# A change to a kernel

A Trainium2 kernel in raw Bass. Each change is traced through the code before it is run; then its result is given, and at the end why.

## The inputs

From the reference program:

~~~python
kernel_name = 'mk_perceiver_d1_seqx_r2_ac9f15'
~~~

The reference program's inputs, by name, type and shape:

~~~text
x: float32 [1, 256, 2048]
ctx_4096: float32 [1, 25088, 2048]
L0_attn_Wq: float32 [2048, 64, 32]
L0_attn_bq: float32 [64, 32]
L0_attn_Wk: float32 [2048, 64, 8]
L0_attn_bk: float32 [64, 8]
L0_attn_Wv: float32 [2048, 64, 8]
L0_attn_bv: float32 [64, 8]
L0_ffn_W_base: float32 [2048, 2048]
L0_ffn_b_base: float32 [2048]
L0_ffn_W_gate: float32 [8, 2048]
L0_ffn_A: float32 [8, 16, 2048]
L0_ffn_B: float32 [8, 2048, 16]
~~~

## The kernel

This version passes the check below. Parts that the changes do not touch are left out, as marked.

~~~python
from contextlib import ExitStack
import concourse.bass as bass
from concourse import mybir
F32 = mybir.dt.float32
U32 = mybir.dt.uint32
ALU = mybir.AluOpType
ACT = mybir.ActivationFunctionType
AX = mybir.AxisListType
F32R = mybir.dt.float32r
P = 128
BANK = 512
LN_EPS = 1e-5
LOWEST = -3.0e38
RING = 2
PLAIN_BANK = 2
SCORE_BANK = 2
MID_BANK = 4
OUT_BANK = 6
def perceiver_block(nc, x, ctx, wq, bq, wk, bk, wv, bv, w_base, b_base, w_gate, lora_a, lora_b, out):
    _, TOK, DIM = x.shape
    KEYS = ctx.shape[1]
    DH, HEADS = bq.shape
    KVH = bk.shape[1]
    REP = HEADS // KVH
    EXPERTS, RANK, _ = lora_a.shape
    OUTF = w_base.shape[0]
    TT = TOK // P
    DC = DIM // P
    KB = 512
    KT = KB // P
    NB = KEYS // KB
    PIECES = 4
    QKC = DH * KVH
    ER = EXPERTS * RANK
    AG = ER + EXPERTS
    SCALE = 1.0 / float(DH) ** 0.5
    FB = OUTF // KB
    OCT = P // 8
    SQ = 32
    QR = P // SQ
    QF = DIM // QR
    RG = KB // SQ
    HALF = QF // 2
    CH = DC // 2
    RING_CH = 4
    RING_TR = 4
    assert TT == 2 and QKC == BANK and ER == P and NB * KB == KEYS and NB % 2 == 1 and DIM == PIECES * BANK
    X_GROUPS = TT * DC // 4
    G_X0 = 0
    G_PT = G_X0 + X_GROUPS
    G_X1 = G_PT + TT * NB
    G_A = G_X1 + X_GROUPS
    G_GATE = G_A + DC // 4
    G_X2 = G_GATE + 1
    H_V = 0
    H_B = H_V + 2 * TT
    H_ATT = H_B + DC // 4
    with ExitStack() as stack:
        def sem(name):
            return stack.enter_context(nc.semaphore(name))
        cursor = [(nc.sbuf_base + 63) // 64 * 64]
        def room(size):
            at = cursor[0]
            cursor[0] += (size + 31) // 32 * 32
            assert cursor[0] <= nc.sbuf_usable_end
            return at
        def put(at, name, shape, dt=F32):
            return nc.alloc_sbuf_tensor_at(name, shape, dt, offset=at)
        def sb(name, shape, dt=F32):
            size = 4
            for n in shape[1:]:
                size *= n
            return put(room(size), name, shape, dt)
        KIB = 1024
# ... lines 75 to 82 left out
        nat_hi = put(at_hi, "nat_hi", [P, PIECES, KT, BANK], F32R)
        nat_lo = put(at_lo, "nat_lo", [P, PIECES, KT, BANK], F32R)
# ... lines 85 to 88 left out
        pt_hi = put(at_probs + 4 * KIB, "pt_hi", [P, TT, KT, P], F32R)
        pt_lo = put(at_probs + 8 * KIB, "pt_lo", [P, TT, KT, P], F32R)
        wq_in = put(at_probs + 12 * KIB, "wq_in", [P, DIM])
        wq_out = put(at_probs + 20 * KIB, "wq_out", [P, QKC])
        acc = sb("acc", [P, TT, DIM])
# ... lines 94 to 98 left out
        x_in = put(at_hi, "x_in", [P, TT, DIM])
        x_hat0 = put(at_hi + 16 * KIB, "x_hat0", [P, TT, DIM])
        x_nat = put(at_chunk, "x_nat", [P, TT, DIM])
# ... lines 102 to 104 left out
        x_hat2 = put(at_hi, "x_hat2", [P, TT, DIM])
# ... lines 106 to 118 left out
        alpha = sb("alpha", [P, TT])
        row_sum = sb("row_sum", [P, TT])
        denom = sb("denom", [P, TT])
        denom_s = sb("denom_s", [P, TT])
        stats = sb("stats", [P, TT, 4, 6])
        mean_var = sb("mean_var", [P, TT, 2])
        var_eps = sb("var_eps", [P, TT])
        std = sb("std", [P, TT])
        ln_a = sb("ln_a", [P, TT])
        ln_b = sb("ln_b", [P, TT])
        late_at = [at_lo + 28 * KIB]
        def late(name, shape, dt=F32):
            size = 4
            for n in shape[1:]:
                size *= n
            at = late_at[0]
            late_at[0] += (size + 31) // 32 * 32
            assert late_at[0] <= at_lo + 32 * KIB
            return put(at, name, shape, dt)
# ... lines 138 to 153 left out
        ps = stack.enter_context(nc.psum_tensor("ps", [P, 8, BANK], F32))
        qk_dram = nc.dram_tensor("qk_dram", (2, TOK, KVH, DH), F32)
        wq_dram = nc.dram_tensor("wq_dram", (DIM, QKC), F32)
        x_loaded = sem("x_loaded")
        raw_loaded = [sem(f"raw_loaded{j}") for j in range(PIECES)]
        quart_loaded = [sem(f"quart_loaded{h}") for h in range(2)]
        bias_loaded = sem("bias_loaded")
# ... lines 161 to 179 left out
        var_ready = sem("var_ready")
        std_ready = sem("std_ready")
# ... lines 182 to 188 left out
        denom_ready = sem("denom_ready")
        out_ready = sem("out_ready")
        acc_updated = sem("acc_updated")
        x_again = sem("x_again")
# ... lines 193 to 207 left out
        att_back = sem("att_back")
# ... lines 209 to 217 left out
        x_dram = x[0].rearrange("(t p) d -> p t d", p=P)
# ... lines 219 to 223 left out
        class Turn:
            def __init__(self, i, step):
                self.i, self.step, self.parity = i, step, (1 + step) % 2
                self.first = isinstance(i, int) and i < 0
                self.last = isinstance(i, int) and 2 * i + 1 + step == NB - 1
            def times(self, n, plus=0):
                if isinstance(self.i, int):
                    return n * (2 * self.i + 1 + self.step) + plus
                return self.i * (2 * n) + n * (1 + self.step) + plus
        FIRST = Turn(-1, 1)
        PAIRS = (NB - 3) // 2
        REST = (Turn(PAIRS, 0), Turn(PAIRS, 1))
        def in_pairs(eng, work, start=0, end=PAIRS):
            with eng.Fori(start, end) as i:
                for step in range(2):
                    work(Turn(i, step))
        block = stack.enter_context(nc.Block())
        @block.sync
        def _(sp):
            def load_rows(j, src):
                sp.dma_start(raw[:, j % 2], src).then_inc(raw_loaded[j], 16)
            def ctx_rows(row0, j):
                return ctx[0, bass.ds(row0, KB), j * BANK:(j + 1) * BANK].rearrange("(t p) d -> p t d", p=P)
            def load_quarters(h, src):
                for a in range(QR):
                    sp.dma_start(quart[a * SQ:(a + 1) * SQ, h], src(a)).then_inc(quart_loaded[h], 16)
            def ctx_quarter(row0, h):
                return lambda a: ctx[0, bass.ds(row0, KB), a * QF + h * HALF:a * QF + (h + 1) * HALF].rearrange(
                    "(r j) x -> j r x", j=SQ)
            def load_in_chunks(to, src, a, done):
                sp.dma_start(to.rearrange("p (c a i) -> p a c i", a=QR, i=SQ)[:, a],
                             src[:, a * QF:(a + 1) * QF].rearrange("p (c i) -> p c i", i=SQ)).then_inc(done, 16)
            sp.dma_start(x_in[:], x_dram).then_inc(x_loaded, 16)
            for h in range(2):
                load_quarters(h, ctx_quarter(0, h))
            for j in range(2):
                load_rows(j, ctx_rows(0, j))
            def stream(turn, rows_src, quarter_src):
                sp.wait_ge(chunk_transposed, turn.times(DC, CH))
                load_quarters(0, quarter_src(0))
                for j in range(2):
                    sp.wait_ge(nat_ready[j], turn.times(1, 1))
                    load_rows(j + 2, ctx_rows(turn.times(KB), j + 2))
                for j in range(2):
                    sp.wait_ge(nat_ready[j + 2], turn.times(1, 1))
                    load_rows(j, rows_src(j))
                if quarter_src(1) is not None:
                    sp.wait_ge(chunk_transposed, turn.times(DC, DC))
                    load_quarters(1, quarter_src(1))
            def next_block(turn):
                row0 = turn.times(KB, KB)
                stream(turn, lambda j: ctx_rows(row0, j), lambda h: ctx_quarter(row0, h))
            next_block(FIRST)
            in_pairs(sp, next_block)
            sp.wait_ge(wq_summed, DC)
            sp.dma_start(wq_in[0:1, :], bq.rearrange("(a d) h -> a (d h)", a=1)).then_inc(bq_loaded, 16)
            next_block(REST[0])
            stream(REST[1], lambda j: wk_rows[:, 4 * j:4 * j + 4, :],
                   lambda h: (lambda a: w_quart[0, 0, a]) if h == 0 else None)
            sp.wait_ge(chunk_used, DC * NB)
            sp.dma_start(x_nat[:], x_dram).then_inc(x_again, 16)
            sp.wait_ge(chunk_transposed, DC * NB)
            for col, b_ in enumerate((bk, bv)):
                sp.dma_start(bias_kv[0:1, col * QKC:(col + 1) * QKC],
# ... lines 288 to 326 left out
        def _(pool):
# ... lines 328 to 334 left out
            def lo_piece(j, ready):
                pool.wait_ge(nat_hi_ready, ready)
                pool.tensor_tensor(nat_lo[:, j], raw[:, j % 2], nat_hi[:, j].bitcast(F32), ALU.subtract).then_inc(nat_ready[j], 1)
            def split_block(turn):
                for j in range(PIECES):
                    lo_piece(j, turn.times(PIECES, j + 1))
            split_block(FIRST)
            with pool.Fori(0, DC) as i:
# ... lines 343 to 349 left out
                pool.wait_ge(wq_stored, i * 16)
                pool.tensor_tensor(w4[:, :, 0], w4[:, :, 0], w4[:, :, 1], ALU.add).then_inc(wq_half, 1)
                pool.tensor_tensor(w4[:, :, 2], w4[:, :, 2], w4[:, :, 3], ALU.add).then_inc(wq_half, 1)
                pool.wait_ge(wq_half, i * 2 + 2)
                pool.tensor_tensor(wq_out[:], w4[:, :, 0], w4[:, :, 2], ALU.add).then_inc(wq_summed, 1)
                pool.wait_ge(wq_summed, i + 1)
                pool.dma_start(wq_dram[bass.ds(i * P, P)], wq_out[:]).then_inc(wq_stored, 16)
# ... lines 357 to 364 left out
        def _(act):
            def bank4(bank):
                return ps[:, bank, :].rearrange("p (a m) -> p a m", a=4)
            def hi_group(g, bank, dst, src):
                act.wait_ge(group_done, g + 1)
                act.copy(dst, src).then_inc(hi_drained, 1)
            def plain_group(h, dst):
                act.wait_ge(plain_done, h + 1)
                act.copy(dst, bank4(PLAIN_BANK + h % 2)).then_inc(plain_drained, 1)
            def hi_x(g0):
                for k in range(X_GROUPS):
                    hi_group(g0 + k, 0, xt_hi[:, (k % 4) * 4:(k % 4) * 4 + 4, (k // 4) * P:(k // 4 + 1) * P],
                             bank4((g0 + k) % RING))
            def hi_chunk(number, c):
                act.wait_ge(chunk_transposed, number + 1)
                if not isinstance(number, int) or number >= RING_CH:
                    act.wait_ge(chunk_used, number + 1 - RING_CH)
                act.copy(ch_hi[:, c % RING_CH, :], tr[:, c % RING_TR, :]).then_inc(chunk_hi, 1)
            def sqrt_var(n):
                act.wait_ge(var_ready, n + 1)
                act.activation(std[:, :], var_eps[:, :], ACT.Sqrt).then_inc(std_ready, 1)
            def hi_piece(j, loads, free, users):
                act.wait_ge(raw_loaded[j], loads)
                if users is not None:
                    act.wait_ge(users, free)
                act.copy(nat_hi[:, j], raw[:, j % 2]).then_inc(nat_hi_ready, 1)
            def softmax(turn):
                new, old = 1 - turn.parity, turn.parity
                for q in range(TT):
                    act.wait_ge(max_ready, turn.times(TT, q + 1 - TT))
                    act.activation(probs[:, q, :], ps[:, SCORE_BANK + TT * new + q, :], ACT.Exp,
                                   bias=neg_max[:, new, q:q + 1],
                                   accum_out=row_sum[:, q:q + 1]).then_inc(probs_ready, 1)
                    act.activation(alpha[:, q:q + 1], neg_max[:, old, q:q + 1], ACT.Exp,
                                   bias=neg_max[:, new, q:q + 1], scale=-1.0).then_inc(alpha_ready, 1)
            def probs_group(turn, q):
                hi_group(turn.times(TT, G_PT + q - TT), q, pt_hi[:, q], bank4(q))
            def row_piece(turn, j):
                hi_piece(j, turn.times(16, 16), turn.times(8, 2 * j + 2 - 8), None if turn.first else out_ready)
            def iteration(turn):
                if not turn.first:
                    softmax(turn)
                for c in range(RING_CH, DC if turn.last else DC + RING_CH):
                    hi_chunk(turn.times(DC, c), c)
                    if c in (5, 6) and not turn.first:
                        probs_group(turn, c - 5)
                    if c == 9:
                        for j in range(3):
                            row_piece(turn, j)
                    if c == 10:
                        row_piece(turn, 3)
            sqrt_var(0)
            hi_x(G_X0)
            for c in range(RING_CH):
                hi_chunk(c, c)
            iteration(FIRST)
# ... lines 421 to 424 left out
            softmax(end)
            for q in range(TT):
                probs_group(end, q)
            for j in range(PIECES):
                hi_piece(j, (NB + 1) * 16, 8 * (NB - 1) + 2 * j + 2, out_ready)
            sqrt_var(1)
            hi_x(G_X1)
            for j in range(PIECES):
                hi_piece(j, (NB + 2) * 16, j + 1, w_used)
            def copy_qk(n, w):
                act.wait_ge(qkv_done, n * TT + 1)
                src = ps[:, QKV_BANKS[n], :].rearrange("p (d g) -> p g d", g=KVH)
                act.copy(qk_nat[:, w, 0, :].rearrange("p (g d) -> p g d", g=KVH), src).then_inc(qkv_copied[True], 1)
            copy_qk(0, 1)
            for j in range(PIECES):
                hi_piece(j, (NB + 3) * 16, PIECES + j + 1, w_used)
            copy_qk(1, 0)
            act.wait_ge(qkv_done, 2 * TT + 1)
            src = ps[:, QKV_BANKS[2], :].rearrange("p (d g) -> p g d", g=KVH)
            act.copy(v_dup[:, 0, :, 0, :], src).then_inc(qkv_copied[True], 1)
            act.copy(v_dup[:, 0, :, 1, :], src).then_inc(qkv_copied[True], 1)
            for k in range(2 * TT):
                if k == 0:
                    act.wait_ge(dve_step, DVE_ONES_STEP)
                plain_group(H_V + k, v_t[:, k // 2, :, (k % 2) * 4:(k % 2) * 4 + 4].rearrange("p m g -> p g m"))
            for k in range(DC // 4):
# ... lines 451 to 453 left out
            hi_group(G_GATE, 0, ag_hi[:, :, ER:AG], ps[:, G_GATE % RING, 0:DC * EXPERTS].rearrange("p (c n) -> p c n", c=DC))
            act.wait_ge(qk_stored, 4 * 16)
            for c in range(RING_CH):
                hi_chunk(DC * NB + c, c)
            for o in range(OCT + 1):
                if o < OCT:
                    act.wait_ge(att_shifted, o + 1)
                    act.activation(att_e[:, o % 2, :], att_e[:, o % 2, :], ACT.Exp, scale=SCALE).then_inc(att_exped, 1)
                if o >= 1:
                    if o - 1 >= 4:
                        act.wait_ge(att_out, o - 4)
                    plain_group(H_ATT + o - 1, att_t[:, (o - 1) % 4])
            sqrt_var(2)
            hi_x(G_X2)
            for t in range(TT):
                act.wait_ge(gate_max, 1)
                act.activation(gate_e[:, t, :], ps[:, MID_BANK + t, ER:AG], ACT.Exp, bias=gate_m[:, t:t + 1],
                               accum_out=gate_s[:, t:t + 1]).then_inc(gate_exped, 1)
# ... lines 472 to 474 left out
        def _(dve):
            chain = [0]
            def link(ins):
                chain[0] += 1
                ins.then_inc(dve_step, 1)
                dve.wait_ge(dve_step, chain[0])
            def bank4(bank):
                return ps[:, bank, :].rearrange("p (a m) -> p a m", a=4)
            def lo_group(g, dst, src, hi):
                dve.wait_ge(hi_drained, g + 1)
                dve.tensor_tensor(dst, src, hi.bitcast(F32), ALU.subtract).then_inc(lo_drained, 1)
            def lo_x(g0):
                for k in range(X_GROUPS):
                    c, t = slice((k % 4) * 4, (k % 4) * 4 + 4), slice((k // 4) * P, (k // 4 + 1) * P)
                    lo_group(g0 + k, xt_lo[:, c, t], bank4((g0 + k) % RING), xt_hi[:, c, t])
            def layer_norm(n, src, dst):
                for t in range(TT):
                    for i in range(4):
                        last = dve.bn_stats(stats[:, t, i, :], src[:, t, i * 512:(i + 1) * 512])
                link(last)
                for t in range(TT):
                    last = dve.bn_aggr(mean_var[:, t, :], stats[:, t].rearrange("p a b -> p (a b)"))
                link(last)
                dve.tensor_scalar(var_eps[:, :], mean_var[:, :, 1], LN_EPS, None, ALU.add).then_inc(var_ready, 1)
                dve.wait_ge(std_ready, n + 1)
                link(dve.reciprocal(ln_a[:, :], std[:, :]))
                link(dve.tensor_tensor(ln_b[:, :], var_eps[:, :], ln_a[:, :], ALU.mult))
                link(dve.tensor_tensor(ln_a[:, :], ln_b[:, :], std[:, :], ALU.add))
                link(dve.tensor_scalar(ln_b[:, :], ln_a[:, :], 0.5, None, ALU.mult))
                link(dve.reciprocal(ln_a[:, :], ln_b[:, :]))
                for t in range(TT):
                    to, from_ = dst[:, t, :], src[:, t, :]
                    if n != 1:
                        to = to.rearrange("p (c a i) -> p a c i", a=QR, i=SQ)
                        from_ = from_.rearrange("p (a c i) -> p a c i", a=QR, i=SQ)
                    dve.tensor_scalar(to, from_, mean_var[:, t, 0:1], ln_a[:, t:t + 1],
                                      ALU.subtract, ALU.mult).then_inc(xhat_ready, 1)
            dve.wait_ge(x_loaded, 16)
            layer_norm(0, x_in, x_hat0)
            link(dve.memset(neg_max[:, 0, :], -LOWEST))
            link(dve.memset(neg_max[:, 1, :], -LOWEST))
            link(dve.memset(denom[:, :], 0.0))
            for t in range(TT):
                dve.memset(acc[:, t, :], 0.0).then_inc(acc_updated, 1)
            lo_x(G_X0)
            def transpose_chunk(number, c, blocks):
                if not isinstance(number, int) or number >= RING_TR:
                    dve.wait_ge(chunk_split, number + 1 - RING_TR)
                if c % CH == 0:
                    dve.wait_ge(quart_loaded[c // CH % 2], blocks)
                src = quart[:, c // CH % 2].rearrange("p r (c i) -> p c r i", i=SQ)[:, c % CH]
                dve.transpose(tr[:, c % RING_TR, :].rearrange("p (r i) -> p r i", i=SQ), src).then_inc(chunk_transposed, 1)
            def lo_chunk(number, c):
                dve.wait_ge(chunk_hi, number + 1)
                dve.tensor_tensor(ch_lo[:, c % RING_CH, :], tr[:, c % RING_TR, :], ch_hi[:, c % RING_CH, :].bitcast(F32),
                                  ALU.subtract).then_inc(chunk_split, 1)
            transpose_chunk(0, 0, 16 * QR)
            for c in range(RING_CH):
                transpose_chunk(c + 1, c + 1, 16 * QR)
                lo_chunk(c, c)
            def maxima(turn):
                new, old = 1 - turn.parity, turn.parity
                dve.wait_ge(max_ready, turn.times(TT, -TT))
                for q in range(TT):
                    if q == 0:
                        dve.wait_ge(scores_ready, turn.times(1))
                    else:
                        dve.wait_ge(chunk_used, turn.times(DC))
                    dve.tensor_reduce(blk_max[:, q:q + 1], ps[:, SCORE_BANK + TT * new + q, :], AX.X, ALU.max,
                                      negate=True).then_inc(blkmax_ready, 1)
                    dve.wait_ge(blkmax_ready, turn.times(TT, q + 1 - TT))
                    dve.tensor_tensor(neg_max[:, new, q:q + 1], neg_max[:, old, q:q + 1],
                                      blk_max[:, q:q + 1], ALU.min).then_inc(max_ready, 1)
            def update(turn):
                dve.wait_ge(acc_updated, turn.times(8, 2 - 8))
                dve.wait_ge(denom_ready, turn.times(1, -1))
                dve.wait_ge(alpha_ready, turn.times(TT))
                dve.tensor_tensor(denom_s[:, :], denom[:, :], alpha[:, :], ALU.mult).then_inc(denom_scaled, 1)
                dve.wait_ge(denom_scaled, turn.times(1))
                dve.tensor_tensor(denom[:, :], denom_s[:, :], row_sum[:, :], ALU.add).then_inc(denom_ready, 1)
                for v in range(8):
                    dc, q = v // TT, v % TT
                    piece = acc[:, q, dc * BANK:(dc + 1) * BANK]
                    dve.wait_ge(out_ready, turn.times(8, v + 1 - 8))
                    dve.scalar_tensor_tensor(piece, piece, alpha[:, q:q + 1], ps[:, OUT_BANK + v % 2, :],
                                             ALU.mult, ALU.add).then_inc(acc_updated, 1)
            def probs_group(turn, q):
                lo_group(turn.times(TT, G_PT + q - TT), pt_lo[:, q], bank4(q), pt_hi[:, q])
            def iteration(turn):
                if not turn.first:
                    maxima(turn)
                for c in range(RING_CH, DC if turn.last else DC + RING_CH):
                    if c + 1 < DC or not turn.last:
                        transpose_chunk(turn.times(DC, c + 1), c + 1,
                                        turn.times(16 * QR, 16 * QR * (2 if c + 1 >= DC else 1)))
                    lo_chunk(turn.times(DC, c), c)
                    if c in (5, 6) and not turn.first:
                        probs_group(turn, c - 5)
                    if c == 9 and not turn.first:
                        update(turn)
            iteration(FIRST)
            in_pairs(dve, iteration)
            iteration(REST[0])
# ... lines 578 to 583 left out
            maxima(end)
            for q in range(TT):
                probs_group(end, q)
            update(end)
            dve.wait_ge(denom_ready, NB)
            dve.wait_ge(acc_updated, 8 * NB + 2)
            link(dve.reciprocal(denom_s[:, :], denom[:, :]))
            dve.wait_ge(x_again, 16)
            for t in range(TT):
                last = dve.scalar_tensor_tensor(acc[:, t, :], acc[:, t, :], denom_s[:, t:t + 1], x_nat[:, t, :],
                                                ALU.mult, ALU.add)
            link(last)
            layer_norm(1, acc, x_nat)
            lo_x(G_X1)
            for n, w in enumerate((1, 0)):
                dve.wait_ge(qkv_done, n * TT + 2)
                src = ps[:, QKV_BANKS[n] + 1, :].rearrange("p (d g) -> p g d", g=KVH)
# ... lines 601 to 610 left out
                     ag_hi[:, :, ER:AG])
            dve.wait_ge(plain_done, H_V + 2 * TT)
            dve.wait_ge(qk_stored, 4 * 16)
            transpose_chunk(DC * NB, 0, 16 * QR * (NB + 1))
            for c in range(RING_CH):
                transpose_chunk(DC * NB + c + 1, c + 1, 16 * QR * (NB + 1))
                lo_chunk(DC * NB + c, c)
            def att_norm(h):
                dve.wait_ge(att_out, 8 * (h + 1))
                for j in range(2):
                    o_ps = ps[:, OUT_BANK + j, 0:32 * (KVH + 1)].rearrange("p (m n) -> p m n", n=KVH + 1)
                    dve.reciprocal(att_rs[:, j, :], o_ps[:, :, KVH]).then_inc(att_recip, 1)
                for j in range(2):
                    o_ps = ps[:, OUT_BANK + j, 0:32 * (KVH + 1)].rearrange("p (m n) -> p n m", n=KVH + 1)
                    dve.wait_ge(att_recip, 2 * h + j + 1)
                    dst = o_norm[:, :, h * 64:(h + 1) * 64].rearrange("p g (m j) -> p g m j", j=2)[:, :, :, j]
                    dve.tensor_tensor(dst, o_ps[:, 0:KVH, :], att_rs[:, j:j + 1, :].broadcast_to([P, KVH, 32]),
                                      ALU.mult).then_inc(att_normed, 1)
                dve.wait_ge(att_normed, 2 * h + 2)
            for o in range(OCT):
# ... lines 631 to 640 left out
                if o == 9:
                    att_norm(0)
            att_norm(1)
            for half in range(2):
                dve.wait_ge(att_back, half + 1)
                for t in range(TT):
                    dst = acc[:, t, :].rearrange("p (d g j) -> p d g j", g=KVH, j=REP)[:, :, 4 * half:4 * half + 4, :]
                    src = ps[:, MID_BANK + half, :].rearrange("p (g t d) -> p t d g", g=4, t=TT)[:, t]
                    last = dve.tensor_tensor(dst, dst, src.unsqueeze(3).broadcast_to([P, DH, 4, REP]), ALU.add)
            link(last)
            layer_norm(2, acc, x_hat2)
            lo_x(G_X2)
            dve.wait_ge(router_done, TT)
            dve.tensor_reduce(gate_m[:, :], ps[:, MID_BANK:MID_BANK + TT, ER:AG], AX.X, ALU.max,
                              negate=True).then_inc(gate_max, 1)
# ... lines 656 to 676 left out
            for t in range(TT):
                dve.tensor_tensor(hw[:, t, :].rearrange("p (e r) -> p e r", e=EXPERTS),
                                  ps[:, MID_BANK + t, 0:ER].rearrange("p (e r) -> p e r", e=EXPERTS),
                                  route[:, t, :].unsqueeze(2).broadcast_to([P, EXPERTS, RANK]),
                                  ALU.mult).then_inc(hw_ready, 1)
            for ob in range(FB):
                for w in range(max(DC * ob, RING_CH), DC * ob + DC):
                    if w + 1 < FB * DC:
                        transpose_chunk(DC * NB + w + 1, w + 1, 16 * QR * (NB + 1 + (w + 1) // DC))
                    lo_chunk(DC * NB + w, w)
                if ob == 0:
                    dve.wait_ge(hwt_done, 1)
                    dve.tensor_copy(hw_t[:, :, :], ps[:, PLAIN_BANK, 0:TT * P].rearrange("p (t m) -> p t m", t=TT)).then_inc(hwt_ready, 1)
                for t in range(TT):
                    piece = acc[:, t, ob * KB:(ob + 1) * KB]
                    dve.wait_ge(base_done, TT * ob + t + 1)
                    dve.tensor_tensor(piece, piece, ps[:, BASE_BANKS[ob % 2] + t, :], ALU.add).then_inc(y_ready, 1)
        @block.tensor
        def _(pe):
            def product(bank, a_hi, a_lo, b_hi, b_lo, start, stop=False):
                out_ = ps[:, bank, 0:b_hi.shape[-1]]
                pe.matmul(out_, a_hi, b_hi, start=start, stop=False)
                pe.matmul(out_, a_hi, b_lo, start=False, stop=False)
                return pe.matmul(out_, a_lo, b_hi, start=False, stop=stop)
            def group(g, bank, ins):
                if not isinstance(g, int) or g >= RING:
                    pe.wait_ge(lo_drained, g + 1 - RING)
                for a, src in enumerate(ins):
                    last = pe.transpose(ps[:, bank, a * P:(a + 1) * P], src, ident[:, :])
                last.then_inc(group_done, 1)
            def x_groups(n, g0, src):
                for k in range(X_GROUPS):
                    if k % 4 == 0:
                        pe.wait_ge(xhat_ready, TT * n + k // 4 + 1)
                    group(g0 + k, (g0 + k) % RING,
                          [src[:, k // 4, ((k % 4) * 4 + a) * P:((k % 4) * 4 + a + 1) * P] for a in range(4)])
            def x_part(part, c, t):
                return part[:, c, t * P:(t + 1) * P]
            def plain_group(h, ins):
                if h >= 2:
                    pe.wait_ge(plain_drained, h - 1)
                for a, src in enumerate(ins):
                    last = pe.transpose(ps[:, PLAIN_BANK + h % 2, a * P:(a + 1) * P], src, ident[:, :])
                last.then_inc(plain_done, 1)
            pe.wait_ge(consts, 1)
            x_groups(0, G_X0, x_hat0)
            pe.wait_ge(lo_drained, G_X0 + X_GROUPS)
            def chunk_scores(turn, c):
                pe.wait_ge(chunk_split, turn.times(DC, c + 1))
                for q in range(TT):
                    last = product(SCORE_BANK + TT * turn.parity + q, x_part(xt_hi, c, q), x_part(xt_lo, c, q),
                                   ch_hi[:, c % RING_CH, :], ch_lo[:, c % RING_CH, :], start=(c == 0), stop=(c == DC - 1))
                    if q == 0 and c == DC - 1:
                        last.then_inc(scores_ready, 1)
                last.then_inc(chunk_used, 1)
            def probs_group(turn, q):
                pe.wait_ge(probs_ready, turn.times(TT, q + 1 - TT))
                group(turn.times(TT, G_PT + q - TT), q, [probs[:, q, a * P:(a + 1) * P] for a in range(4)])
            def weighted_rows(turn):
                pe.wait_ge(lo_drained, turn.times(TT, G_PT))
                for dc in range(PIECES):
                    pe.wait_ge(nat_ready[dc], turn.times(1))
                    for q in range(TT):
                        v = TT * dc + q
                        pe.wait_ge(acc_updated, turn.times(8, v + 1 - 8))
                        for t in range(KT):
                            last = product(OUT_BANK + v % 2, pt_hi[:, q, t, :], pt_lo[:, q, t, :],
                                           nat_hi[:, dc, t, :], nat_lo[:, dc, t, :], start=(t == 0), stop=(t == KT - 1))
                        last.then_inc(out_ready, 1)
            def iteration(turn):
                for c in range(DC):
                    chunk_scores(turn, c)
                    if c in (2, 3) and not turn.first:
                        probs_group(turn, c - 2)
                    if c == 5 and not turn.first:
                        weighted_rows(turn)
# ... lines 753 to 760 left out
            x_groups(1, G_X1, x_nat)
            pe.wait_ge(lo_drained, G_X1 + X_GROUPS)
            pe.wait_ge(dve_step, DVE_BIAS_STEP)
            pe.wait_ge(bias_loaded, 2 * 16)
            bias = (bias_kv[0:1, 0:QKC], wq_out[0:1, :], bias_kv[0:1, QKC:2 * QKC])
            for n in range(3):
# ... lines 767 to 772 left out
                for c in range(DC):
                    if c % 4 == 0:
                        pe.wait_ge(nat_ready[c // 4], NB + n + 1)
                    for t in range(TT):
                        last = product(QKV_BANKS[n] + t, x_part(xt_hi, c, t), x_part(xt_lo, c, t),
# ... lines 778 to 848 left out
            for ob in range(FB):
# ... lines 850 to 854 left out
                for c in range(DC):
                    w = DC * ob + c
                    pe.wait_ge(chunk_split, DC * NB + w + 1)
                    for t in range(TT):
                        last = product(bank + t, x_part(xt_hi, c, t), x_part(xt_lo, c, t),
# ... lines 860 to 869 left out
                              start=False, stop=True).then_inc(base_done, 1)
QKV_BANKS = (4, 6, 4)
BASE_BANKS = (6, 4)
DVE_BIAS_STEP = 11
DVE_ONES_STEP = 21
_INS = ["x", "ctx_4096", "L0_attn_Wq", "L0_attn_bq", "L0_attn_Wk", "L0_attn_bk", "L0_attn_Wv", "L0_attn_bv",
        "L0_ffn_W_base", "L0_ffn_b_base", "L0_ffn_W_gate", "L0_ffn_A", "L0_ffn_B"]
def kernel(**inputs):
    import numpy as np
    import concourse.bacc as bacc
    from concourse.bass_utils import run_bass_kernel_spmd
    nc = bacc.Bacc("TRN2", target_bir_lowering=False, num_devices=1)
    arrays, args = {}, []
    for name in _INS:
        a = np.ascontiguousarray(inputs[name])
        arrays[f"in_{name}_dram"] = a
        args.append(nc.dram_tensor(f"in_{name}_dram", a.shape, mybir.dt.from_np(a.dtype), kind="ExternalInput").ap())
    out = nc.dram_tensor("out_dram", inputs["x"].shape, F32, kind="ExternalOutput").ap()
    perceiver_block(nc, *args, out)
    result = run_bass_kernel_spmd(nc, [arrays], core_ids=[0])
    return result.results[0]["out_dram"]
~~~

## The check

Each version is built for the chip and then run in the instruction-level simulator with its race detector on. The run must end, and the outputs must be finite and agree with the reference within bounds. A version can fail by a data race, a semaphore race, a deadlock, NaN or inf, wrong values, a read of memory that it has not written, or a refusal by the build. The simulator fills memory that was never written with NaN and refuses most reads of bytes that still belong to an earlier tile. The race detector takes semaphore waits and drains, with what follows from them, as order. Queue order serves between TensorE's matmuls and transposes, except in the row-tile case below; on another engine it does not order a compute instruction's write after an earlier compute instruction's read, whatever the distance. It also counts as data races, when nothing orders them, two engines on one PSUM bank and 32-partition quadrant, reads included; two matmuls from different row tiles of one tiling mode into one bank and quadrant; and two Pool instructions in which different Q7 cores both read or both write the same 16 partitions, the cores being counted from each operand's start partition. A wait on an engine's compute instruction covers its earlier compute instructions. Most reads of SBUF or PSUM bytes last written under another tensor's name are refused, padding included.

## Change 1, to the kernel above

~~~diff
--- before.py
+++ after.py
@@ -44,6 +44,7 @@
     CH = DC // 2
     RING_CH = 4
     RING_TR = 4
+    AHEAD = 3
     assert TT == 2 and QKC == BANK and ER == P and NB * KB == KEYS and NB % 2 == 1 and DIM == PIECES * BANK
     X_GROUPS = TT * DC // 4
     G_X0 = 0
@@ -52,6 +53,7 @@
     G_A = G_X1 + X_GROUPS
     G_GATE = G_A + DC // 4
     G_X2 = G_GATE + 1
+    X_START = (G_X0, G_X1, G_X2)
     H_V = 0
     H_B = H_V + 2 * TT
     H_ATT = H_B + DC // 4
@@ -226,10 +228,13 @@
                 self.i, self.step, self.parity = i, step, (1 + step) % 2
                 self.first = isinstance(i, int) and i < 0
                 self.last = isinstance(i, int) and 2 * i + 1 + step == NB - 1
+                self.over = isinstance(i, int) and 2 * i + 1 + step == NB
             def times(self, n, plus=0):
                 if isinstance(self.i, int):
                     return n * (2 * self.i + 1 + self.step) + plus
                 return self.i * (2 * n) + n * (1 + self.step) + plus
+        def piece_of(v, by_tiles):
+            return (v % PIECES, v // PIECES) if by_tiles else (v // TT, v % TT)
         FIRST = Turn(-1, 1)
         PAIRS = (NB - 3) // 2
         REST = (Turn(PAIRS, 0), Turn(PAIRS, 1))
@@ -253,7 +258,8 @@
             def load_in_chunks(to, src, a, done):
                 sp.dma_start(to.rearrange("p (c a i) -> p a c i", a=QR, i=SQ)[:, a],
                              src[:, a * QF:(a + 1) * QF].rearrange("p (c i) -> p c i", i=SQ)).then_inc(done, 16)
-            sp.dma_start(x_in[:], x_dram).then_inc(x_loaded, 16)
+            for t in range(TT):
+                sp.dma_start(x_in[:, t], x_dram[:, t]).then_inc(x_loaded, 16)
             for h in range(2):
                 load_quarters(h, ctx_quarter(0, h))
             for j in range(2):
@@ -371,8 +377,8 @@
             def plain_group(h, dst):
                 act.wait_ge(plain_done, h + 1)
                 act.copy(dst, bank4(PLAIN_BANK + h % 2)).then_inc(plain_drained, 1)
-            def hi_x(g0):
-                for k in range(X_GROUPS):
+            def hi_x_tile(g0, tile):
+                for k in range(tile * X_GROUPS // TT, (tile + 1) * X_GROUPS // TT):
                     hi_group(g0 + k, 0, xt_hi[:, (k % 4) * 4:(k % 4) * 4 + 4, (k // 4) * P:(k // 4 + 1) * P],
                              bank4((g0 + k) % RING))
             def hi_chunk(number, c):
@@ -380,9 +386,11 @@
                 if not isinstance(number, int) or number >= RING_CH:
                     act.wait_ge(chunk_used, number + 1 - RING_CH)
                 act.copy(ch_hi[:, c % RING_CH, :], tr[:, c % RING_TR, :]).then_inc(chunk_hi, 1)
-            def sqrt_var(n):
-                act.wait_ge(var_ready, n + 1)
-                act.activation(std[:, :], var_eps[:, :], ACT.Sqrt).then_inc(std_ready, 1)
+            def hi_layer_norm(n):
+                for t in range(TT):
+                    act.wait_ge(var_ready, TT * n + t + 1)
+                    act.activation(std[:, t:t + 1], var_eps[:, t:t + 1], ACT.Sqrt).then_inc(std_ready, 1)
+                    hi_x_tile(X_START[n], t)
             def hi_piece(j, loads, free, users):
                 act.wait_ge(raw_loaded[j], loads)
                 if users is not None:
@@ -401,6 +409,8 @@
                 hi_group(turn.times(TT, G_PT + q - TT), q, pt_hi[:, q], bank4(q))
             def row_piece(turn, j):
                 hi_piece(j, turn.times(16, 16), turn.times(8, 2 * j + 2 - 8), None if turn.first else out_ready)
+            ROWS = {9: (0, 1, 2), 10: (3,)}
+            FIRST_ROWS = {5: (0,), 7: (1,), 13: (2,), 17: (3,)}
             def iteration(turn):
                 if not turn.first:
                     softmax(turn)
@@ -408,13 +418,9 @@
                     hi_chunk(turn.times(DC, c), c)
                     if c in (5, 6) and not turn.first:
                         probs_group(turn, c - 5)
-                    if c == 9:
-                        for j in range(3):
-                            row_piece(turn, j)
-                    if c == 10:
-                        row_piece(turn, 3)
-            sqrt_var(0)
-            hi_x(G_X0)
+                    for j in (FIRST_ROWS if turn.first else ROWS).get(c, ()):
+                        row_piece(turn, j)
+            hi_layer_norm(0)
             for c in range(RING_CH):
                 hi_chunk(c, c)
             iteration(FIRST)
@@ -426,9 +432,8 @@
             for q in range(TT):
                 probs_group(end, q)
             for j in range(PIECES):
-                hi_piece(j, (NB + 1) * 16, 8 * (NB - 1) + 2 * j + 2, out_ready)
-            sqrt_var(1)
-            hi_x(G_X1)
+                hi_piece(j, (NB + 1) * 16, 8 * (NB - 1) + PIECES + j + 1, out_ready)
+            hi_layer_norm(1)
             for j in range(PIECES):
                 hi_piece(j, (NB + 2) * 16, j + 1, w_used)
             def copy_qk(n, w):
@@ -463,8 +468,7 @@
                     if o - 1 >= 4:
                         act.wait_ge(att_out, o - 4)
                     plain_group(H_ATT + o - 1, att_t[:, (o - 1) % 4])
-            sqrt_var(2)
-            hi_x(G_X2)
+            hi_layer_norm(2)
             for t in range(TT):
                 act.wait_ge(gate_max, 1)
                 act.activation(gate_e[:, t, :], ps[:, MID_BANK + t, ER:AG], ACT.Exp, bias=gate_m[:, t:t + 1],
@@ -483,40 +487,45 @@
             def lo_group(g, dst, src, hi):
                 dve.wait_ge(hi_drained, g + 1)
                 dve.tensor_tensor(dst, src, hi.bitcast(F32), ALU.subtract).then_inc(lo_drained, 1)
-            def lo_x(g0):
-                for k in range(X_GROUPS):
+            def lo_x_tile(g0, tile):
+                for k in range(tile * X_GROUPS // TT, (tile + 1) * X_GROUPS // TT):
                     c, t = slice((k % 4) * 4, (k % 4) * 4 + 4), slice((k // 4) * P, (k // 4 + 1) * P)
                     lo_group(g0 + k, xt_lo[:, c, t], bank4((g0 + k) % RING), xt_hi[:, c, t])
-            def layer_norm(n, src, dst):
-                for t in range(TT):
+            def layer_norm(n, src, dst, before=None):
+                def statistics(t):
+                    if before is not None:
+                        before(t)
                     for i in range(4):
                         last = dve.bn_stats(stats[:, t, i, :], src[:, t, i * 512:(i + 1) * 512])
-                link(last)
-                for t in range(TT):
-                    last = dve.bn_aggr(mean_var[:, t, :], stats[:, t].rearrange("p a b -> p (a b)"))
-                link(last)
-                dve.tensor_scalar(var_eps[:, :], mean_var[:, :, 1], LN_EPS, None, ALU.add).then_inc(var_ready, 1)
-                dve.wait_ge(std_ready, n + 1)
-                link(dve.reciprocal(ln_a[:, :], std[:, :]))
-                link(dve.tensor_tensor(ln_b[:, :], var_eps[:, :], ln_a[:, :], ALU.mult))
-                link(dve.tensor_tensor(ln_a[:, :], ln_b[:, :], std[:, :], ALU.add))
-                link(dve.tensor_scalar(ln_b[:, :], ln_a[:, :], 0.5, None, ALU.mult))
-                link(dve.reciprocal(ln_a[:, :], ln_b[:, :]))
-                for t in range(TT):
+                    link(last)
+                    link(dve.bn_aggr(mean_var[:, t, :], stats[:, t].rearrange("p a b -> p (a b)")))
+                    dve.tensor_scalar(var_eps[:, t:t + 1], mean_var[:, t, 1:2], LN_EPS, None, ALU.add).then_inc(var_ready, 1)
+                def normalise(t):
+                    inverse, other = ln_a[:, t:t + 1], ln_b[:, t:t + 1]
+                    dve.wait_ge(std_ready, TT * n + t + 1)
+                    link(dve.reciprocal(inverse, std[:, t:t + 1]))
+                    link(dve.tensor_tensor(other, var_eps[:, t:t + 1], inverse, ALU.mult))
+                    link(dve.tensor_tensor(inverse, other, std[:, t:t + 1], ALU.add))
+                    link(dve.tensor_scalar(other, inverse, 0.5, None, ALU.mult))
+                    link(dve.reciprocal(inverse, other))
                     to, from_ = dst[:, t, :], src[:, t, :]
                     if n != 1:
                         to = to.rearrange("p (c a i) -> p a c i", a=QR, i=SQ)
                         from_ = from_.rearrange("p (a c i) -> p a c i", a=QR, i=SQ)
-                    dve.tensor_scalar(to, from_, mean_var[:, t, 0:1], ln_a[:, t:t + 1],
+                    dve.tensor_scalar(to, from_, mean_var[:, t, 0:1], inverse,
                                       ALU.subtract, ALU.mult).then_inc(xhat_ready, 1)
-            dve.wait_ge(x_loaded, 16)
-            layer_norm(0, x_in, x_hat0)
+                statistics(0)
+                normalise(0)
+                statistics(1)
+                lo_x_tile(X_START[n], 0)
+                normalise(1)
+                lo_x_tile(X_START[n], 1)
+            layer_norm(0, x_in, x_hat0, lambda t: dve.wait_ge(x_loaded, 16 * (t + 1)))
             link(dve.memset(neg_max[:, 0, :], -LOWEST))
             link(dve.memset(neg_max[:, 1, :], -LOWEST))
             link(dve.memset(denom[:, :], 0.0))
             for t in range(TT):
                 dve.memset(acc[:, t, :], 0.0).then_inc(acc_updated, 1)
-            lo_x(G_X0)
             def transpose_chunk(number, c, blocks):
                 if not isinstance(number, int) or number >= RING_TR:
                     dve.wait_ge(chunk_split, number + 1 - RING_TR)
@@ -528,10 +537,13 @@
                 dve.wait_ge(chunk_hi, number + 1)
                 dve.tensor_tensor(ch_lo[:, c % RING_CH, :], tr[:, c % RING_TR, :], ch_hi[:, c % RING_CH, :].bitcast(F32),
                                   ALU.subtract).then_inc(chunk_split, 1)
-            transpose_chunk(0, 0, 16 * QR)
-            for c in range(RING_CH):
-                transpose_chunk(c + 1, c + 1, 16 * QR)
-                lo_chunk(c, c)
+            def first_chunks(number, blocks):
+                for c in range(AHEAD):
+                    transpose_chunk(number + c, c, blocks)
+                for c in range(RING_CH):
+                    lo_chunk(number + c, c)
+                    transpose_chunk(number + c + AHEAD, c + AHEAD, blocks)
+            first_chunks(0, 16 * QR)
             def maxima(turn):
                 new, old = 1 - turn.parity, turn.parity
                 dve.wait_ge(max_ready, turn.times(TT, -TT))
@@ -545,33 +557,44 @@
                     dve.wait_ge(blkmax_ready, turn.times(TT, q + 1 - TT))
                     dve.tensor_tensor(neg_max[:, new, q:q + 1], neg_max[:, old, q:q + 1],
                                       blk_max[:, q:q + 1], ALU.min).then_inc(max_ready, 1)
-            def update(turn):
+            def rescale(turn):
                 dve.wait_ge(acc_updated, turn.times(8, 2 - 8))
                 dve.wait_ge(denom_ready, turn.times(1, -1))
                 dve.wait_ge(alpha_ready, turn.times(TT))
                 dve.tensor_tensor(denom_s[:, :], denom[:, :], alpha[:, :], ALU.mult).then_inc(denom_scaled, 1)
                 dve.wait_ge(denom_scaled, turn.times(1))
                 dve.tensor_tensor(denom[:, :], denom_s[:, :], row_sum[:, :], ALU.add).then_inc(denom_ready, 1)
-                for v in range(8):
-                    dc, q = v // TT, v % TT
+            def add_pieces(turn, vs):
+                for v in vs:
+                    dc, q = piece_of(v, turn.over)
                     piece = acc[:, q, dc * BANK:(dc + 1) * BANK]
                     dve.wait_ge(out_ready, turn.times(8, v + 1 - 8))
                     dve.scalar_tensor_tensor(piece, piece, alpha[:, q:q + 1], ps[:, OUT_BANK + v % 2, :],
                                              ALU.mult, ALU.add).then_inc(acc_updated, 1)
             def probs_group(turn, q):
                 lo_group(turn.times(TT, G_PT + q - TT), pt_lo[:, q], bank4(q), pt_hi[:, q])
+            following = {4: [], 5: [7], 6: [8], 7: [9], 8: [10], 9: [11, 12]}
+            following.update({c: [c + AHEAD] for c in range(10, DC + RING_CH)})
             def iteration(turn):
+                def transposes(c):
+                    for n in following[c]:
+                        if n < DC or not turn.last:
+                            transpose_chunk(turn.times(DC, n), n, turn.times(16 * QR, 16 * QR * (2 if n >= DC else 1)))
                 if not turn.first:
                     maxima(turn)
                 for c in range(RING_CH, DC if turn.last else DC + RING_CH):
-                    if c + 1 < DC or not turn.last:
-                        transpose_chunk(turn.times(DC, c + 1), c + 1,
-                                        turn.times(16 * QR, 16 * QR * (2 if c + 1 >= DC else 1)))
                     lo_chunk(turn.times(DC, c), c)
+                    if c != 9:
+                        transposes(c)
                     if c in (5, 6) and not turn.first:
                         probs_group(turn, c - 5)
-                    if c == 9 and not turn.first:
-                        update(turn)
+                    if c == 9:
+                        if not turn.first:
+                            rescale(turn)
+                            add_pieces(turn, range(0, 3))
+                        transposes(c)
+                        if not turn.first:
+                            add_pieces(turn, range(3, 8))
             iteration(FIRST)
             in_pairs(dve, iteration)
             iteration(REST[0])
@@ -584,17 +607,17 @@
             maxima(end)
             for q in range(TT):
                 probs_group(end, q)
-            update(end)
-            dve.wait_ge(denom_ready, NB)
-            dve.wait_ge(acc_updated, 8 * NB + 2)
-            link(dve.reciprocal(denom_s[:, :], denom[:, :]))
-            dve.wait_ge(x_again, 16)
-            for t in range(TT):
-                last = dve.scalar_tensor_tensor(acc[:, t, :], acc[:, t, :], denom_s[:, t:t + 1], x_nat[:, t, :],
-                                                ALU.mult, ALU.add)
-            link(last)
-            layer_norm(1, acc, x_nat)
-            lo_x(G_X1)
+            rescale(end)
+            def x1_tile(t):
+                add_pieces(end, range(PIECES * t, PIECES * (t + 1)))
+                dve.wait_ge(acc_updated, 8 * (NB - 1) + 2 + PIECES * (t + 1))
+                if t == 0:
+                    dve.wait_ge(denom_ready, NB)
+                    link(dve.reciprocal(denom_s[:, :], denom[:, :]))
+                    dve.wait_ge(x_again, 16)
+                link(dve.scalar_tensor_tensor(acc[:, t, :], acc[:, t, :], denom_s[:, t:t + 1], x_nat[:, t, :],
+                                              ALU.mult, ALU.add))
+            layer_norm(1, acc, x_nat, x1_tile)
             for n, w in enumerate((1, 0)):
                 dve.wait_ge(qkv_done, n * TT + 2)
                 src = ps[:, QKV_BANKS[n] + 1, :].rearrange("p (d g) -> p g d", g=KVH)
@@ -611,10 +634,7 @@
                      ag_hi[:, :, ER:AG])
             dve.wait_ge(plain_done, H_V + 2 * TT)
             dve.wait_ge(qk_stored, 4 * 16)
-            transpose_chunk(DC * NB, 0, 16 * QR * (NB + 1))
-            for c in range(RING_CH):
-                transpose_chunk(DC * NB + c + 1, c + 1, 16 * QR * (NB + 1))
-                lo_chunk(DC * NB + c, c)
+            first_chunks(DC * NB, 16 * QR * (NB + 1))
             def att_norm(h):
                 dve.wait_ge(att_out, 8 * (h + 1))
                 for j in range(2):
@@ -641,15 +661,14 @@
                 if o == 9:
                     att_norm(0)
             att_norm(1)
-            for half in range(2):
-                dve.wait_ge(att_back, half + 1)
-                for t in range(TT):
+            def x2_tile(t):
+                for half in range(2):
+                    dve.wait_ge(att_back, half + 1)
                     dst = acc[:, t, :].rearrange("p (d g j) -> p d g j", g=KVH, j=REP)[:, :, 4 * half:4 * half + 4, :]
                     src = ps[:, MID_BANK + half, :].rearrange("p (g t d) -> p t d g", g=4, t=TT)[:, t]
                     last = dve.tensor_tensor(dst, dst, src.unsqueeze(3).broadcast_to([P, DH, 4, REP]), ALU.add)
-            link(last)
-            layer_norm(2, acc, x_hat2)
-            lo_x(G_X2)
+                link(last)
+            layer_norm(2, acc, x_hat2, x2_tile)
             dve.wait_ge(router_done, TT)
             dve.tensor_reduce(gate_m[:, :], ps[:, MID_BANK:MID_BANK + TT, ER:AG], AX.X, ALU.max,
                               negate=True).then_inc(gate_max, 1)
@@ -681,9 +700,9 @@
                                   ALU.mult).then_inc(hw_ready, 1)
             for ob in range(FB):
                 for w in range(max(DC * ob, RING_CH), DC * ob + DC):
-                    if w + 1 < FB * DC:
-                        transpose_chunk(DC * NB + w + 1, w + 1, 16 * QR * (NB + 1 + (w + 1) // DC))
                     lo_chunk(DC * NB + w, w)
+                    if w + AHEAD < FB * DC:
+                        transpose_chunk(DC * NB + w + AHEAD, w + AHEAD, 16 * QR * (NB + 1 + (w + AHEAD) // DC))
                 if ob == 0:
                     dve.wait_ge(hwt_done, 1)
                     dve.tensor_copy(hw_t[:, :, :], ps[:, PLAIN_BANK, 0:TT * P].rearrange("p (t m) -> p t m", t=TT)).then_inc(hwt_ready, 1)
@@ -734,15 +753,14 @@
                 group(turn.times(TT, G_PT + q - TT), q, [probs[:, q, a * P:(a + 1) * P] for a in range(4)])
             def weighted_rows(turn):
                 pe.wait_ge(lo_drained, turn.times(TT, G_PT))
-                for dc in range(PIECES):
+                for v in range(TT * PIECES):
+                    dc, q = piece_of(v, turn.over)
                     pe.wait_ge(nat_ready[dc], turn.times(1))
-                    for q in range(TT):
-                        v = TT * dc + q
-                        pe.wait_ge(acc_updated, turn.times(8, v + 1 - 8))
-                        for t in range(KT):
-                            last = product(OUT_BANK + v % 2, pt_hi[:, q, t, :], pt_lo[:, q, t, :],
-                                           nat_hi[:, dc, t, :], nat_lo[:, dc, t, :], start=(t == 0), stop=(t == KT - 1))
-                        last.then_inc(out_ready, 1)
+                    pe.wait_ge(acc_updated, turn.times(8, v + 1 - 8))
+                    for t in range(KT):
+                        last = product(OUT_BANK + v % 2, pt_hi[:, q, t, :], pt_lo[:, q, t, :],
+                                       nat_hi[:, dc, t, :], nat_lo[:, dc, t, :], start=(t == 0), stop=(t == KT - 1))
+                    last.then_inc(out_ready, 1)
             def iteration(turn):
                 for c in range(DC):
                     chunk_scores(turn, c)
@@ -870,8 +888,8 @@
                               start=False, stop=True).then_inc(base_done, 1)
 QKV_BANKS = (4, 6, 4)
 BASE_BANKS = (6, 4)
-DVE_BIAS_STEP = 11
-DVE_ONES_STEP = 21
+DVE_BIAS_STEP = 18
+DVE_ONES_STEP = 36
 _INS = ["x", "ctx_4096", "L0_attn_Wq", "L0_attn_bq", "L0_attn_Wk", "L0_attn_bk", "L0_attn_Wv", "L0_attn_bv",
         "L0_ffn_W_base", "L0_ffn_b_base", "L0_ffn_W_gate", "L0_ffn_A", "L0_ffn_B"]
 def kernel(**inputs):
~~~

### Trace

1. The hunks in order.
 - Constants: `AHEAD = 3`, `X_START`; `Turn.over`; `piece_of`.
 - SP: the single load of `x_in` becomes two DMAs, both incrementing `x_loaded` by 16.
 - ACT: `hi_layer_norm(n)` does the square root per tile (`var_ready`, `std_ready` now count 2 per norm) and interleaves the hi copies. Row pieces of the first turn move to c = 5, 7, 13, 17. The final `hi_piece` waits for `8 * (NB - 1) + PIECES + j + 1` of `out_ready`.
 - DVE: `layer_norm` per tile with a `before` callback; `first_chunks`; `rescale`/`add_pieces`; the `following` table; `x1_tile`, `x2_tile`; the expert loop transposes 3 ahead.
 - PE: `weighted_rows` uses `piece_of`, by tile in the end turn.
 - `DVE_BIAS_STEP` 11 to 18, `DVE_ONES_STEP` 21 to 36.

2. Input load. SP issues `sp.dma_start(x_in[:, t], x_dram[:, t]).then_inc(x_loaded, 16)` for t = 0, 1 with no wait between. DVE runs `dve.wait_ge(x_loaded, 16 * (t + 1))`: 16 before the statistics of tile 0, 32 before tile 1.
 Can 16 be reached other than by the first DMA? Both are in flight together, and nothing gates the second on the first's completion or on DVE's wait. The Trainium skill's DMA page states that completion is not FIFO per issuing engine, and that two in-flight DMAs sharing one semaphore can satisfy a wait with the later one's increments. So 16 may come from tile 1's DMA, or from a mixture. DVE would then read `x_in[:, 0]` before it landed. The old code had one DMA and one wait at 16.
 The nearby loads avoid this: each `raw_loaded[j]` is reloaded only after `nat_ready[j]`, and each `quart_loaded[h]` wait takes all four increments of 16 before the next set is issued. This is a wait that different increments can meet.

3. Layer norm 0 otherwise. DVE links the last `bn_stats`, then `bn_aggr`, and writes `var_eps[:, 0:1]`, with `var_ready` = 1. ACT's square root brings `std_ready` to 1. Five linked steps follow, then `xhat_ready` = 1.
 PE transposes groups 0 and 1; group 2 needs `lo_drained` 1. DVE does statistics(1), then `lo_x_tile(0, 0)`. ACT has already entered `hi_x_tile` for tile 0, so `hi_drained` reaches 4 and the ring advances. ACT then takes `var_ready` 2, which statistics(1) gave before the lo group. No cycle here.

4. Step constants. Per norm the links were 2 + 5 = 7; now they are 2 × (2 + 5) = 14. Norm 0 plus three memset links was 10 and is now 17. The next link, the reciprocal of `denom`, was 11 and is now 18, if the lines left out before it hold no other link. The bias user's own link is in lines left out; the total to the end of norm 1 grows by 7 + 7 plus one extra link in `x1_tile`, 15 in all, so 21 becomes 36, as written. The first constant shifts by 7, to 18, consistent with a link before norm 1.

5. Chunk ring. `first_chunks` transposes 0, 1, 2, then lo 0, 3, lo 1, 4, lo 2, 5, lo 3, 6. Transpose 6 needs `chunk_split` 3; lo 2 gave it. `following` gives 7 at c = 5, 8 at 6, 9, 10, then 11 and 12 at 9, 13 at 10, and 22 at 19. Transpose 12 needs `chunk_split` 9 within the turn; lo 8 gave it. The next turn starts with chunks up to 6 transposed, so every number occurs once. At n = 16, issued at c = 13, `quart_loaded[0]` wants 128 per turn, and SP's load is gated by `chunk_transposed` at 8 only. Closed. In the expert loop w = 4 transposes 7, which also continues from 6.

6. First-turn rows. ACT writes `nat_hi[:, 0]` at c = 5 over `x_in`, same bytes at `at_hi`. It has passed `group_done` 8 in `hi_x_tile`, which follows PE's reads and DVE's `xhat_ready`. Closed. Piece 3 at c = 17 needs chunk 17, whose quarter load precedes SP's wait for `nat_ready[0]`. No cycle.

7. Normal turn at c = 9. `rescale`, adds 0 to 2, transposes 11 and 12, adds 3 to 7. The two transposes need only lo 8, already issued, so PE's pieces proceed; ACT's row pieces wait for `out_ready`, which these adds release. Closed.

8. End turn. By tile, v = 4 + j uses `nat_hi[:, j]` for the last time, so ACT's threshold is right as a reuse guard. Can it be reached? Its four pieces come before `hi_layer_norm(1)`:
 `hi_piece(j, (NB + 1) * 16, 8 * (NB - 1) + PIECES + j + 1, out_ready)`.
 The definition of `end` is left out, but the printed counts (`denom_ready, NB`, `over`) fix its index at NB. PE waits for `acc_updated` ≥ 8·NB + v + 1 − 8. The counter stands at 2 + 8·(NB − 1) + adds, so piece v needs v − 1 adds: v = 4 needs 3, 5 needs 4, 6 needs 5.
 DVE in `x1_tile(0)` makes adds 0 to 3, hence 4. Then `statistics(0)` ends and `normalise(0)` waits for `std_ready` 3. The fifth add is in `x1_tile(1)`, after that wait.
 ACT gives `std_ready` 3 only after `hi_piece(2)`, which wants 7 end-turn products, v = 6 among them. PE's v = 6 wants the fifth add. ACT waits on PE, PE on DVE, DVE on ACT. This is a closed cycle on every schedule, late in the run.

9. Later parts. `x2_tile` repeats the `att_back` waits, which are monotone and harmless. After `link(last)`, tile 0 is ordered before its statistics. PE's `x_groups` needs `xhat_ready` 2n + 1 and 2n + 2, unchanged in count.

10. Weighing. Two faults stand. Step 8's deadlock is certain, but sits at the end of the attention stream. Step 2's shared `x_loaded` is met by DVE's very first wait; the detector judges order, not the schedule that happened, so two unordered DMA increments behind a wait for 16 are reported whichever lands first. If same-queue DMAs were taken as ordered, the hang would be the outcome instead. The forecast is the semaphore race first, with the hang behind it.

Verdict before the run: it fails with a semaphore race (chance of passing: 3 in 100).

### Result

The version failed with a semaphore race.

~~~text
SemaphoreRace: DVE (I-1479) waits for semaphore $100 x_loaded >= 16, which can be met by SP (I-116) (incremented it to 16) and also by SP (I-117) (incremented it to 32): on hardware the wait may pass after either.
~~~

## Trying a fix

Step 2 found this: SP (I-116) and SP (I-117), the two `x_in` tile loads, can each meet DVE (I-1479)'s wait for semaphore $100 `x_loaded` >= 16. Each load needs its own semaphore. Step 8's cycle also needs ACT's pieces 2 and 3 moved behind `hi_layer_norm(1)`.

~~~diff
--- before.py
+++ after.py
@@ -157,5 +157,5 @@
         qk_dram = nc.dram_tensor("qk_dram", (2, TOK, KVH, DH), F32)
         wq_dram = nc.dram_tensor("wq_dram", (DIM, QKC), F32)
-        x_loaded = sem("x_loaded")
+        x_loaded = [sem(f"x_loaded{t}") for t in range(TT)]
         raw_loaded = [sem(f"raw_loaded{j}") for j in range(PIECES)]
         quart_loaded = [sem(f"quart_loaded{h}") for h in range(2)]
@@ -260,5 +260,5 @@
                              src[:, a * QF:(a + 1) * QF].rearrange("p (c i) -> p c i", i=SQ)).then_inc(done, 16)
             for t in range(TT):
-                sp.dma_start(x_in[:, t], x_dram[:, t]).then_inc(x_loaded, 16)
+                sp.dma_start(x_in[:, t], x_dram[:, t]).then_inc(x_loaded[t], 16)
             for h in range(2):
                 load_quarters(h, ctx_quarter(0, h))
@@ -432,7 +432,9 @@
             for q in range(TT):
                 probs_group(end, q)
-            for j in range(PIECES):
+            for j in range(2):
                 hi_piece(j, (NB + 1) * 16, 8 * (NB - 1) + PIECES + j + 1, out_ready)
             hi_layer_norm(1)
+            for j in range(2, PIECES):
+                hi_piece(j, (NB + 1) * 16, 8 * (NB - 1) + PIECES + j + 1, out_ready)
             for j in range(PIECES):
                 hi_piece(j, (NB + 2) * 16, j + 1, w_used)
@@ -521,5 +523,5 @@
                 normalise(1)
                 lo_x_tile(X_START[n], 1)
-            layer_norm(0, x_in, x_hat0, lambda t: dve.wait_ge(x_loaded, 16 * (t + 1)))
+            layer_norm(0, x_in, x_hat0, lambda t: dve.wait_ge(x_loaded[t], 16))
             link(dve.memset(neg_max[:, 0, :], -LOWEST))
             link(dve.memset(neg_max[:, 1, :], -LOWEST))
~~~

Each `x_loaded[t]` has one increment, so its wait names one load. Before the norm, ACT now needs only products up to v = 5, which DVE's four adds release. `std_ready` 3 then lets DVE make the adds that v = 6 and 7 want, and the piece order of `nat_hi_ready` stays. The remaining risk lies in left-out lines: another user of `x_loaded`, SP's weight loads, or the link totals behind 18 and 36. A pass is likely. Chance of passing: 85 in 100.

The patched version passed the check.

The run confirms that the patched version has neither a reported race nor a hang. It was not run on a chip. Separate semaphores cure the early wait and keep both loads in flight. They are not the only cure, as "Each load needs its own semaphore" suggests: a wait for the full 32 before the statistics of tile 0 would also be sound, but would hold tile 0 until both loads have landed. The move of `hi_piece(2)` and `hi_piece(3)` opens step 8's cycle by the printed counts, but no run tested that hunk alone. It gives up copying these two pieces before ACT's work for `hi_layer_norm(1)`. SP's left-out weight loads were assumed to allow it.

## Why change 1 failed

With several DMAs in flight on one semaphore, a count below their full total does not say which data has landed. The Trainium skill's DMA page gives the rule: completion is not FIFO per issuing engine, and two in-flight DMAs on one semaphore can satisfy a wait before the earlier one has landed. Before change 1 one DMA loaded all of `x_in`, and the wait was for its full 16. The page reports stale partitions on trn2 from this pattern, so a chip could read stale rows too; not run for this kernel.

The trace in hindsight. The forecast was right. Step 2 decided it.

Step 5 is false where "`quart_loaded[0]` wants 128 per turn". The target is `turn.times(16 * QR, 16 * QR * 2)`, that is 128 in total in the first turn and 64 more each turn; its conclusion stands.

Step 4's "The next link, the reciprocal of `denom`, was 11" rests on left-out lines between the iterations and `maxima(end)`; the growth of 15, from 21 to 36, recounts.

Step 8's cycle recounts: v = 6 needs 5 adds, DVE has made 4, and `hi_piece(2)` wants 7 products. The left-out end turn on PE is assumed. The cycle itself was never run: the race came first, and the patched version had already moved the two pieces that close it.

To carry over. When one DMA is split into several that are in flight together and the reader waits for each part, give each part its own semaphore; a partial count on a shared one does not say which part has landed.
